# A change to a kernel

A Trainium2 kernel in raw Bass. Each change is traced through the code before it is run; then its result is given, and at the end why.

## The inputs

From the reference program:

~~~python
kernel_name = 'mk_conv_seq_d1_conv_nchw256_136b67'
_drawn_inputs = setup_inputs
def setup_inputs(seed: int = 0):
    np.random.seed(seed)
    _w = jnp.asarray
    def _rec_inputs():
        import jax
        import jax.numpy as jnp
        _gk = jax.random.key(seed)
        x = -0.0002928 + 1 * jax.random.normal(jax.random.fold_in(_gk, 1), (4, 256, 64, 64), jnp.float32)
        return x
    x = _rec_inputs()
    def _L0_conv_setup():
        import jax, jax.numpy as jnp
        import numpy as np
        B, C, H, W = (4, 256, 64, 64)
        CK = C // 8
        key = jax.random.key(seed)
        ks = jax.random.split(key, 9)
        s = 0.02
        return {'x': jax.random.normal(ks[0], (B, C, H, W), dtype=jnp.float32), 'Wq': jax.random.normal(ks[1], (CK, C), dtype=jnp.float32) * s, 'bq': jnp.zeros((CK,), dtype=jnp.float32), 'Wk': jax.random.normal(ks[2], (CK, C), dtype=jnp.float32) * s, 'bk': jnp.zeros((CK,), dtype=jnp.float32), 'Wv': jax.random.normal(ks[3], (C, C), dtype=jnp.float32) * s, 'bv': jnp.zeros((C,), dtype=jnp.float32), 'gamma': jnp.asarray(0.01, dtype=jnp.float32), 'Wf': jax.random.normal(ks[4], (C, 2 * C), dtype=jnp.float32) * s, 'bf': jnp.zeros((C,), dtype=jnp.float32)}
    _L0_conv_all = _L0_conv_setup()
    _L0_conv_in = {k: v for k, v in _L0_conv_all.items() if k in ('Wq', 'bq', 'Wk', 'bk', 'Wv', 'bv', 'gamma', 'Wf', 'bf', )}
    del _L0_conv_all
    return {
        "x": x,
        "L0_conv_Wq": _L0_conv_in["Wq"],
        "L0_conv_bq": _L0_conv_in["bq"],
        "L0_conv_Wk": _L0_conv_in["Wk"],
        "L0_conv_bk": _L0_conv_in["bk"],
        "L0_conv_Wv": _L0_conv_in["Wv"],
        "L0_conv_bv": _L0_conv_in["bv"],
        "L0_conv_gamma": _L0_conv_in["gamma"],
        "L0_conv_Wf": _L0_conv_in["Wf"],
        "L0_conv_bf": _L0_conv_in["bf"],
    }
def setup_inputs(seed=0):
    import zlib
    import numpy as np
    out = dict(_drawn_inputs(seed))
    spreads = {'L0_conv_bq': (0.0, 2.0),
     'L0_conv_bk': (0.0, 2.0),
     'L0_conv_bv': (0.0, 2.0),
     'L0_conv_bf': (0.0, 0.1)}
    factors = {'L0_conv_Wq': 25.934, 'L0_conv_Wk': 25.584, 'L0_conv_Wv': 25.517}
    for name, (base, spread) in spreads.items():
        noise = np.random.default_rng([zlib.crc32(name.encode()), seed]).standard_normal(out[name].shape)
        drawn = base * np.exp(spread * noise) if base else spread * noise
        out[name] = jnp.asarray(drawn.astype(out[name].dtype))
    for name, factor in factors.items():
        out[name] = (out[name] * factor).astype(out[name].dtype)
    return out
~~~

## The kernel

This version passes the check below. Parts that the changes do not touch are left out, as marked.

~~~python
import concourse.bass as bass
from concourse import mybir
from contextlib import ExitStack
F32 = mybir.dt.float32
F32R = mybir.dt.float32r
ALU = mybir.AluOpType
ACT = mybir.ActivationFunctionType
AX_X = mybir.AxisListType.X
P = 128
W = 512
def attention_conv(nc, x, wkqT, wv, wf1T, wf2T, vectors, out):
    IMAGES, C_IN, N = x.shape
    CK = wkqT.shape[1] // 2
    VECTORS = vectors.shape[1]
    KT = C_IN // P
    CHUNKS = N // W
    JT = N // P
    JC = W // P
    I = 256
    BLOCKS = N // I
    IT = I // P
    JQ = 4
    QUADS = JT // JQ
    STEPS = BLOCKS * QUADS
    SLOTS = 12
    AHEAD = 12
    HALVES = 2 * STEPS
    BANKS = 4
    CV = C_IN + 2
    LATE = CHUNKS - 2
    OUTS = 3
    R3 = 3 * CK
    SQ = 32
    GROUPS = P // SQ
    CT = C_IN // SQ
    LANDED = 16 * GROUPS
    SCALE = float(CK) ** -0.5
    assert C_IN == KT * P == 2 * P and R3 == 96 and CHUNKS == 8 and BLOCKS == 16 and QUADS == 8 and OUTS == 3
    BETWEEN = {2: 8, 3: 9, 4: 10, 5: 11}
    MADE = {q: k for k, q in enumerate((0, 1, 8, 2, 9, 3, 10, 4, 11, 5, 6, 7))}
    USES = [len(range(r, BLOCKS, OUTS)) for r in range(OUTS)]
    x_v = x.rearrange("b (k p) n -> b p k n", p=P)
    out_v = out.rearrange("b (c q) n -> b q c n", q=SQ)
    conv_d = nc.dram_tensor("conv_d", (IMAGES, C_IN, N), F32, kind="Internal").ap()
    conv_v = conv_d.rearrange("b (k p) n -> b p k n", p=P)
    conv_q = conv_d.rearrange("b (c q) n -> b q c n", q=SQ)
    with ExitStack() as ctx:
        def sb(name, shape, dt):
            return ctx.enter_context(nc.sbuf_tensor(name, shape, dt))
        def sem(name):
            return ctx.enter_context(nc.semaphore(name))
        keys = sb("keys", [R3, N], F32R)
        queries = sb("queries", [R3, N], F32R)
        val_hi = sb("val_hi", [P, JT, CV], F32R)
        val_lo = sb("val_lo", [P, JT, C_IN], F32R)
        raw = sb("raw", [P, SLOTS, JQ, I], F32)
        hi = sb("hi", [P, 2, JQ * I], F32R)
        lo = sb("lo", [P, 2, JQ * I], F32R)
        xf = sb("xf", [P, 2, KT, W], F32)
# ... lines 60 to 64 left out
        top_m = sb("top_m", [P, OUTS, I], F32)
# ... lines 66 to 79 left out
        kq_rest = sb("kq_rest", [P, W], F32)
        q_raw = sb("q_raw", [P, W], F32)
        bkkqq = sb("bkkqq", [P, 1], F32)
        vec = sb("vec", [P, VECTORS], F32)
        bias = sb("bias", [P, KT], F32)
        bv_c, bf_c, gam = vec[:, 0:KT], vec[:, KT:2 * KT], vec[:, 2 * KT:2 * KT + 1]
# ... lines 86 to 91 left out
        ps_s = ctx.enter_context(nc.psum_tensor("ps_s", [P, BANKS, 2, I], F32))
        ps_p = ctx.enter_context(nc.psum_tensor("ps_p", [P, 2, W], F32))
        ps_o = ctx.enter_context(nc.psum_tensor("ps_o", [P, 2, W], F32))
        wkq_loaded, wvf_loaded, wf2_loaded = sem("wkq_loaded"), sem("wvf_loaded"), sem("wf2_loaded")
        vec_loaded = sem("vec_loaded")
        wkq_hi_done, wf2_hi_done, wvf_hi_done = sem("wkq_hi_done"), sem("wf2_hi_done"), sem("wvf_hi_done")
        wkq_split, wf2_split, wvf_split = sem("wkq_split"), sem("wf2_split"), sem("wvf_split")
        wvf_ready, id_zeroed, id_made, ones_done = sem("wvf_ready"), sem("id_zeroed"), sem("id_made"), sem("ones_done")
        x_loaded = [sem(f"x_loaded{i}") for i in range(2)]
        x_hi_done, x_split = sem("x_hi_done"), sem("x_split")
        kq_ready, bkq_spread = sem("kq_ready"), sem("bkq_spread")
        k_rest_done, q_rest_done, k_copied, q_copied = sem("k_rest_done"), sem("q_rest_done"), sem("k_copied"), sem("q_copied")
        q_raw_done, q_rounded = sem("q_raw_done"), sem("q_rounded")
        kq_seen, wkq_zeroed = sem("kq_seen"), sem("wkq_zeroed")
        k_hi_done, q_hi_done, k_out, q_out = sem("k_hi_done"), sem("q_hi_done"), sem("k_out"), sem("q_out")
        conv_ready, conv_done = sem("conv_ready"), sem("conv_done")
# ... lines 108 to 113 left out
        m_done, sub0_half, sub0_done, hi0_half = sem("m_done"), sem("sub0_half"), sem("sub0_done"), sem("hi0_half")
        sub_done, hi_done, p_done, lo_done, pv_done = (
            sem("sub_done"), sem("hi_done"), sem("p_done"), sem("lo_done"), sem("pv_done"))
# ... lines 117 to 121 left out
        def span(c):
            return slice(c * W, (c + 1) * W)
        def snap(eng, value):
            return value if isinstance(value, int) else eng.snap(value)
        def store_piece(queue, b, n, i, g):
            at = n * I + i * P + g * SQ
            queue.dma_start(out_v[bass.ds(b, 1), :, :, at:at + SQ].rearrange("b q c n -> q (b c) n"),
                            result[g * SQ:(g + 1) * SQ, n % OUTS, :, i * SQ:(i + 1) * SQ]).then_inc(
                                stored[n % OUTS], 16)
        def images(eng, project, attend, finish_last):
            def project_image(b, first):
                for c in range(CHUNKS):
                    project(b, c, first)
            def attend_image(b, last_image):
                attend(b, 0, 0, last_image)
                with eng.Fori(0, 4) as t:
                    for k in range(1, 4):
                        attend(b, t * 3 + k, k % 3, last_image)
                for n in range(13, BLOCKS):
                    attend(b, n, n % 3, last_image)
# ... lines 142 to 149 left out
        def _(sp):
            def load_x(b, c):
                sp.dma_start(xf[:, c % 2], x_v[bass.ds(b, 1), :, :, span(c)].rearrange(
                    "b p k n -> p (b k) n")).then_inc(x_loaded[c % 2], 16)
            def store_conv(b, c):
                for ot in range(KT):
                    sp.wait_ge(conv_done, b * (2 * CHUNKS) + (2 * c + ot + 1))
                    sp.dma_start(conv_v[bass.ds(b, 1), :, ot, span(c)].rearrange("b p n -> p (b n)"),
                                 conv_st[:, ot]).then_inc(conv_stored[ot], 16)
            def load_conv(b, n):
                sp.wait_ge(stored[n % OUTS], b * (LANDED * IT * USES[n % OUTS]) + LANDED * IT * (n // OUTS + 1))
                for i in range(IT):
                    for g in range(GROUPS):
                        at = n * I + i * P + g * SQ
                        sp.dma_start(result[g * SQ:(g + 1) * SQ, n % OUTS, :, i * SQ:(i + 1) * SQ], conv_q[
                            bass.ds(b, 1), :, :, at:at + SQ].rearrange(
                            "b q c n -> q (b c) n")).then_inc(conv_loaded[n % OUTS], 16)
            def store(b, n):
                sp.wait_ge(finished, b * BLOCKS + (n + 1))
                for i in range(IT):
                    for g in range(GROUPS):
                        store_piece(sp, b, n, i, g)
            def store_last(b, n):
                for i in range(IT):
                    sp.wait_ge(half_finished, i + 1)
                    for g in range(GROUPS if i == 0 else GROUPS // 2):
                        store_piece(sp, b, n, i, g)
            def project_image(b, first):
                for c in range(CHUNKS):
                    if c + 2 < CHUNKS and (c > 0 or first):
                        sp.wait_ge(x_split, b * CHUNKS + (c + 1))
                        load_x(b, c + 2)
                    store_conv(b, c)
# ... lines 183 to 200 left out
                        load_conv(b, n + OUTS)
            for i in range(OUTS):
                sp.sem_inc(stored[i], LANDED * IT)
            load_x(0, 0)
            sp.dma_start(vec[:], vectors).then_inc(vec_loaded, 16)
            sp.dma_start(wf2_raw, wf2T.rearrange("(k p) n -> p k n", p=P)).then_inc(wf2_loaded, 16)
            sp.dma_start(wv_raw, wv.rearrange("(k p) n -> p k n", p=P)).then_inc(wvf_loaded, 16)
            sp.dma_start(wf1_raw, wf1T.rearrange("(k p) n -> p k n", p=P)).then_inc(wvf_loaded, 16)
            load_x(0, 1)
            project_image(0, True)
# ... lines 211 to 217 left out
        def _(pe):
# ... lines 219 to 230 left out
            def warm_up():
                pe.wait_ge(id_made, 1)
                for _ in range(12):
                    nc.tensor.matmul(ps_s[:, 0, 0, 0:P], ident[:], ident[:], start=True, stop=True)
            def product3(dst, a_hi, a_lo, b_hi, b_lo, halfway=None, hi_first=False):
                terms = [(a, b, k) for k in range(KT) for a, b in ((a_hi, b_hi), (a_hi, b_lo), (a_lo, b_hi))]
                if hi_first:
                    terms = ([(a, b_hi, k) for k in range(KT) for a in (a_hi, a_lo)]
                             + [(a_hi, b_lo, k) for k in range(KT)])
                for i, (a, b, k) in enumerate(terms):
                    if i == (KT * 2 if hi_first else len(terms) // 2) and halfway:
                        halfway()
                    last = nc.tensor.matmul(dst, a(k), b(k), start=(i == 0), stop=(i == len(terms) - 1))
                return last
            def x_hi(c):
                return hi[:, c % 2].rearrange("p (k n) -> p k n", k=KT)
            def x_lo(c):
                return lo[:, c % 2].rearrange("p (k n) -> p k n", k=KT)
            def scores(base, made, jq, n):
                for half in range(2):
                    h = 2 * made + half
                    if h >= BANKS:
                        pe.wait_ge(max_done, base + (h - BANKS + 1))
                    for jl in range(2):
                        j = jq * JQ + 2 * half + jl
                        last = nc.tensor.matmul(ps_s[:, h % BANKS, jl], keys[:, j * P:(j + 1) * P],
                                                queries[:, bass.ds(n * I, I)], start=True, stop=True)
                    last.then_inc(s_ready, 1)
            def project(b, c, first):
                C = snap(pe, b * CHUNKS + c)
                start = first and c == 0
                finishing = not first and c == 0
                last_chunk = c == CHUNKS - 1
                def project_kq(c, C):
                    pe.wait_ge(x_hi_done, C + 1)
                    for k in range(KT):
                        nc.tensor.matmul(ps_p[:, 0], wkq_both[:, k].rearrange("p u r c -> p (u r c)"), x_hi(c)[:, k, :],
                                         start=(k == 0), stop=False)
                    pe.wait_ge(x_split, C + 1)
                    for k in range(KT):
                        last = nc.tensor.matmul(ps_p[:, 0], wkq_high[:, k].rearrange("p u r c -> p (u r c)"),
                                                x_lo(c)[:, k, :], start=False, stop=(k == KT - 1))
                    last.then_inc(kq_ready, 1)
                def convolve(dst, ot, halfway=None):
                    product3(dst, lambda k: wf2_hi[:, k, ot * P:(ot + 1) * P],
                             lambda k: wf2_lo[:, k, ot * P:(ot + 1) * P],
                             lambda k: x_hi(c)[:, k, :], lambda k: x_lo(c)[:, k, :], halfway).then_inc(conv_ready, 1)
                def project_values(j):
                    if j % 2 == 0:
                        pe.wait_ge(v_free, C * 2 + (j // 2 + 1))
                    last = product3(ps_o[:, j // 2, (j % 2) * C_IN:(j % 2 + 1) * C_IN],
                                    lambda k: x_hi(c)[:, k, j * P:(j + 1) * P], lambda k: x_lo(c)[:, k, j * P:(j + 1) * P],
                                    lambda k: wvf_hi[:, k], lambda k: wvf_lo[:, k])
                    if j % 2:
                        last.then_inc(v_ready, 1)
                def early_scores(q):
                    scores(b * HALVES, MADE[q], q % QUADS, q // QUADS)
                if last_chunk:
                    pe.wait_ge(k_out, C + 1)
                    pe.wait_ge(k_copied, C + 1)
                    early_scores(c)
                    for j in range(JC):
                        project_values(j)
                    pe.wait_ge(q_raw_done, b * (CHUNKS - LATE) + (CHUNKS - LATE))
                    convolve(ps_p[:, 0], 0)
                    pe.wait_ge(conv_done, C * 2)
# ... lines 297 to 341 left out
            def attend(b, n, r, last_image):
                B = snap(pe, b * BLOCKS + n)
                Q = snap(pe, B * QUADS)
                H = snap(pe, Q * 2)
# ... lines 346 to 360 left out
                def values(t, i, v, p, width, opens, closes, tiles=range(JQ)):
                    for jl in tiles:
                        j = t * JQ + jl
                        last = nc.tensor.matmul(ps_o[:, i, 0:width], p[:, t % 2, jl * I + i * P:jl * I + (i + 1) * P],
                                                v[:, j, 0:width], start=opens and jl == 0, stop=closes and jl == JQ - 1,
                                                skip_group_check=True)
                    return last
                def lead(t, i):
                    if t == 0:
                        pe.wait_ge(o_scaled, B * IT + (i + 1 - IT))
                    values(t, i, val_hi, hi, CV, t == 0, False)
                    values(t, i, val_lo, hi, C_IN, False, False)
                def trail(t, i):
                    last = values(t, i, val_hi, lo, CV, False, t == QUADS - 1)
                    if i == IT - 1:
                        last.then_inc(pv_done, 1)
                    elif t == QUADS - 1:
                        last.then_inc(o_half_ready, 1)
                def lead_first():
                    pe.wait_ge(hi0_half, b + 1)
                    for two in (range(0, 2), range(2, JQ)):
                        if two[0]:
                            pe.wait_ge(hi_done, Q + 1)
                        for i in range(IT):
                            if two[0] == 0:
                                pe.wait_ge(v_free, b * (2 * CHUNKS) + (2 * CHUNKS + 1 + i))
                            values(0, i, val_hi, hi, CV, True, False, two)
                            values(0, i, val_lo, hi, C_IN, False, False, two)
                for t in range(QUADS):
                    if first and t == 2:
                        pe.wait_ge(q_out, b * CHUNKS + CHUNKS)
                        pe.wait_ge(q_copied, b * CHUNKS + CHUNKS)
                    if first and t == 0:
                        scores_ahead(t)
# ... lines 395 to 421 left out
        def _(act):
# ... lines 423 to 425 left out
            act.wait_ge(wkq_loaded, 16)
            nc.scalar.activation(wkq_high[:, :, :, 0], wkq_pair, ACT.Copy).then_inc(wkq_hi_done, 1)
            nc.scalar.activation(wkq_both[:, :, :, 0], wkq_pair, ACT.Copy).then_inc(wkq_hi_done, 1)
            def split_x(b, c):
                act.wait_ge(x_loaded[c % 2], b * (8 * CHUNKS) + 16 * (c // 2 + 1))
                nc.scalar.activation(hi[:, c % 2], xf[:, c % 2].rearrange("p k n -> p (k n)"),
                                     ACT.Copy).then_inc(x_hi_done, 1)
            def keep_scores(base, made, slot, folded=False):
                for half in range(2):
                    act.wait_ge(max_done if folded else s_ready, base + (2 * made + half + 1))
                    nc.scalar.activation(raw[:, slot, 2 * half:2 * half + 2], ps_s[:, (2 * made + half) % BANKS],
                                         ACT.Copy).then_inc(raw_done, 1)
            def project(b, c, first):
                C = snap(act, b * CHUNKS + c)
# ... lines 440 to 442 left out
                def kq_hi(c, C):
                    act.wait_ge(kq_ready, C + 1)
                    nc.scalar.activation(keys[0:CK, span(c)], ps_p[0:CK, 0], ACT.Identity,
                                         bias=bkkqq[0:CK]).then_inc(k_hi_done, 1)
                    if c < LATE:
                        nc.scalar.activation(queries[2 * CK:R3, span(c)], ps_p[2 * CK:R3, 0], ACT.Identity,
                                             bias=bkkqq[2 * CK:R3]).then_inc(q_hi_done, 1)
                    else:
                        act.wait_ge(q_out, C)
                        nc.scalar.activation(q_raw[2 * CK:P], ps_p[2 * CK:P, 0], ACT.Identity,
                                             bias=bkkqq[2 * CK:P]).then_inc(q_raw_done, 1)
                def conv_out(src, ot, C=C):
                    act.wait_ge(conv_ready, C * 2 + (ot + 1))
                    if not start:
                        act.wait_ge(conv_stored[ot], C * 16)
                    nc.scalar.activation(conv_st[:, ot], src, ACT.Identity, bias=bias[:, ot:ot + 1]).then_inc(conv_done, 1)
                def values_out(h):
                    act.wait_ge(v_ready, C * 2 + (h + 1))
                    nc.scalar.activation(val_hi[:, c * JC + 2 * h:c * JC + 2 * h + 2, 0:C_IN],
                                         ps_o[:, h].rearrange("p (j c) -> p j c", j=2), ACT.Copy).then_inc(v_hi_done, 1)
                def early_scores(q):
                    keep_scores(b * HALVES, MADE[q], q, last_chunk)
                if last_chunk:
# ... lines 466 to 472 left out
                    nc.scalar.activation(hi[:, 0, 0:2 * I], raw[:, 0, 0:2].rearrange("p j i -> p (j i)"), ACT.Exp,
                                         scale=SCALE).then_inc(hi0_half, 1)
                    act.wait_ge(sub0_done, b + 1)
                    nc.scalar.activation(hi[:, 0, 2 * I:4 * I], raw[:, 0, 2:4].rearrange("p j i -> p (j i)"), ACT.Exp,
                                         scale=SCALE).then_inc(hi_done, 1)
                    act.wait_ge(conv_done, C * 2 + 2)
                    exponential(b * STEPS, 0, 0)
                    return
                if start:
                    split_x(0, 0)
                    act.wait_ge(wf2_loaded, 16)
                    nc.scalar.activation(wf2_hi[:], wf2_raw, ACT.Copy).then_inc(wf2_hi_done, 1)
                    act.wait_ge(vec_loaded, 16)
                    act.wait_ge(bkq_spread, 1)
                kq_hi(c, C)
                if start:
                    act.wait_ge(wvf_ready, 1)
                    nc.scalar.activation(wvf_hi[:], ps_o[:, :, 0:C_IN], ACT.Copy, scale=gam).then_inc(wvf_hi_done, 1)
                    act.wait_ge(wvf_split, 1)
                if finishing:
                    act.wait_ge(pv_done, b * STEPS)
                elif not start:
# ... lines 495 to 501 left out
                if c == CHUNKS - 2:
                    kq_hi(c + 1, C + 1)
                    early_scores(c)
                else:
                    conv_out(ps_p[:, 1], 1)
                    early_scores(c)
            def exponential_hi(t, slot):
                nc.scalar.activation(hi[:, t % 2], raw[:, slot].rearrange("p j i -> p (j i)"), ACT.Exp,
                                     scale=SCALE).then_inc(hi_done, 1)
            def exponential(Q, t, slot):
                if not (isinstance(Q, int) and Q + t == 0):
                    act.wait_ge(lo_done, Q + t)
                nc.scalar.activation(ps_p[:].rearrange("p h n -> p (h n)"), raw[:, slot].rearrange("p j i -> p (j i)"),
                                     ACT.Exp, scale=SCALE).then_inc(p_done, 1)
            def attend(b, n, r, last_image):
                B = snap(act, b * BLOCKS + n)
                Q = snap(act, B * QUADS)
                H = snap(act, Q * 2)
# ... lines 520 to 534 left out
            def finish_last(b):
                act.wait_ge(half_finished, IT)
                for g in range(GROUPS // 2, GROUPS):
                    store_piece(act, b - 1, BLOCKS - 1, IT - 1, g)
            images(act, project, attend, finish_last)
        @block.vector
        def _(dve):
# ... lines 542 to 546 left out
            def spread_bkq():
                dve.wait_ge(vec_loaded, 16)
                nc.vector.memset(bkkqq[R3:P], 0.0)
                nc.vector.tensor_copy(bkkqq[0:CK], bkq[0:CK])
                last = nc.vector.tensor_copy(bkkqq[2 * CK:R3], bkq[CK:2 * CK])
                last.then_inc(bkq_spread, 1)
            def setup_wf2():
                dve.wait_ge(wf2_hi_done, 1)
                nc.vector.tensor_tensor(wf2_lo[:], wf2_raw, wf2_hi[:].bitcast(F32), ALU.subtract).then_inc(wf2_split, 1)
            def setup_values():
                dve.wait_ge(wvf_hi_done, 1)
                nc.vector.scalar_tensor_tensor(wvf_lo[:], ps_o[:, :, 0:C_IN], gam, wvf_hi[:].bitcast(F32),
                                               ALU.mult, ALU.subtract)
                nc.vector.scalar_tensor_tensor(bias[:], ps_s[:, 0, 0:KT, 0], gam, bf_c, ALU.mult, ALU.add).then_inc(wvf_split, 1)
            dve.sem_inc(v_free, 2)
            def split_x(C, c):
                dve.wait_ge(x_hi_done, C + 1)
                nc.vector.tensor_tensor(lo[:, c % 2], xf[:, c % 2].rearrange("p k n -> p (k n)"), hi[:, c % 2].bitcast(F32),
                                        ALU.subtract).then_inc(x_split, 1)
            def fold_scores(base, made, old, new, halves=(0, 1), at_once=False):
                for half in halves:
                    h = 2 * made + half
                    scores = ps_s[:, (2 * made + half) % BANKS]
                    dve.wait_ge(s_ready if at_once else raw_done, base + (h + 1))
                    if half == 0 and old is None:
                        nc.vector.tensor_copy(top[:, new], scores).then_inc(max_done, 1)
                    else:
                        dve.wait_ge(max_done, base + h)
                        nc.vector.tensor_tensor(top[:, new], scores, top[:, new if half else old],
                                                ALU.max).then_inc(max_done, 1)
            def reduce_top(folded):
                dve.wait_ge(max_done, folded)
                nc.vector.tensor_tensor(top_j[:], top[:, 0, 0], top[:, 0, 1], ALU.max).then_inc(top_j_done, 1)
            def turn_top(B):
                dve.wait_ge(top_j_done, B + 1)
                nc.vector.transpose(top_turned[:], top_j[:]).then_inc(top_t_done, 1)
            def reduce_turned(B):
                dve.wait_ge(top_t_done, B + 1)
                nc.vector.tensor_reduce(top_group[:].unsqueeze(2), top_turned[:].rearrange("p (u k) -> p u k", k=32), AX_X,
                                        ALU.max).then_inc(top_group_done, 1)
            def top_across(B):
                dve.wait_ge(top_group_done, B + 1)
                nc.vector.tensor_copy(top_over[:], top_group[P // 2:P]).then_inc(half_over, 1)
                dve.wait_ge(half_over, B + 1)
                nc.vector.tensor_tensor(top_half[:], top_group[0:P // 2], top_over[:], ALU.max).then_inc(half_done, 1)
                dve.wait_ge(half_done, B + 1)
                nc.vector.tensor_copy(top_over[0:32], top_half[32:64]).then_inc(quarter_over, 1)
                dve.wait_ge(quarter_over, B + 1)
                nc.vector.tensor_tensor(top_all[0:32], top_half[0:32], top_over[0:32], ALU.max).then_inc(quarter_done, 1)
                dve.wait_ge(quarter_done, B + 1)
                nc.vector.tensor_copy(top_all[32:64], top_all[0:32]).then_inc(half_filled, 1)
                dve.wait_ge(half_filled, B + 1)
                nc.vector.tensor_copy(top_all[64:P], top_all[0:64]).then_inc(top_all_done, 1)
            def spread_top(B, r):
                dve.wait_ge(top_all_done, B + 1)
                nc.vector.transpose(top_m[:, r], top_all[:].unsqueeze(2).broadcast_to((P, I // 32, 32))).then_inc(m_done, 1)
            def subtract_first(B):
                dve.wait_ge(m_done, B + 1)
                for half, done in enumerate((sub0_half, sub0_done)):
                    two = raw[:, 0, 2 * half:2 * half + 2]
                    nc.vector.tensor_tensor(two, two, top_m[:, 0].unsqueeze(1).broadcast_to((P, 2, I)),
                                            ALU.subtract).then_inc(done, 1)
            def split_p(Q, t):
                dve.wait_ge(p_done, Q + (t + 1))
                nc.vector.tensor_tensor(lo[:, t % 2], ps_p[:].rearrange("p h n -> p (h n)"), hi[:, t % 2].bitcast(F32),
                                        ALU.subtract).then_inc(lo_done, 1)
            def normalise(B, i, first=False):
                if i == 0:
                    dve.wait_ge(o_half_ready, B + 1)
                else:
                    dve.wait_ge(pv_done, B * QUADS + QUADS)
                nc.vector.reciprocal(inv[:, i:i + 1], ps_o[:, i, C_IN:C_IN + 1]).then_inc(inv_done, 1)
                dve.wait_ge(inv_done, B * IT + (i + 1))
                if i == 0 and not first:
                    dve.wait_ge(o_turned, B)
                nc.vector.tensor_scalar(o_norm[:, i], ps_o[:, i, 0:C_IN], inv[:, i:i + 1], None,
                                        ALU.mult).then_inc(o_scaled, 1)
            def turn_out(B):
                dve.wait_ge(o_scaled, (B + 1) * IT)
                nc.vector.transpose(o_turn[:], o_norm[:].rearrange("p i (c q) -> p c i q", q=SQ)).then_inc(o_turned, 1)
            def finish_image(b):
                normalise(b * BLOCKS - 1, 1)
                turn_out(b * BLOCKS - 1)
            def finish_tile(i):
                dve.wait_ge(o_scaled, IMAGES * BLOCKS * IT - IT + i + 1)
                nc.vector.transpose(o_turn[:, :, i], o_norm[:, i].rearrange("p (c q) -> p c q", q=SQ)).then_inc(half_turned, 1)
                dve.wait_ge(half_turned, i + 1)
                last = result[:, (BLOCKS - 1) % OUTS, :, i * SQ:(i + 1) * SQ]
                if i == 0:
                    dve.wait_ge(conv_loaded[0], IMAGES * (LANDED * IT * USES[0]))
                nc.vector.tensor_tensor(last, o_turn[:, :, i], last, ALU.add).then_inc(half_finished, 1)
            def finish_last(b):
                normalise(b * BLOCKS - 1, 1)
                finish_tile(1)
            def project(b, c, first):
                C = snap(dve, b * CHUNKS + c)
                start = first and c == 0
                finishing = not first and c == 0
                last_chunk = c == CHUNKS - 1
                def kq_lo(c, C):
                    dve.wait_ge(k_hi_done, C + 1)
                    nc.vector.scalar_tensor_tensor(kq_rest[CK:2 * CK], ps_p[0:CK, 0], bkkqq[0:CK],
                                                   keys[0:CK, span(c)].bitcast(F32), ALU.add,
                                                   ALU.subtract).then_inc(k_rest_done, 1)
                    dve.wait_ge(k_rest_done, C + 1)
                    nc.vector.tensor_tensor(keys[2 * CK:R3, span(c)], ps_p[CK:2 * CK, 0], kq_rest[CK:2 * CK],
                                            ALU.add).then_inc(k_out, 1)
                    if c >= LATE:
                        return
                    if c == 0 and not first:
                        dve.wait_ge(q_out, C)
                    dve.wait_ge(q_hi_done, b * LATE + (c + 1))
                    nc.vector.scalar_tensor_tensor(kq_rest[R3:P], ps_p[2 * CK:R3, 0], bkkqq[2 * CK:R3],
                                                   queries[2 * CK:R3, span(c)].bitcast(F32), ALU.add,
                                                   ALU.subtract).then_inc(q_rest_done, 1)
                    dve.wait_ge(q_rest_done, C + 1)
                    nc.vector.tensor_tensor(queries[CK:2 * CK, span(c)], ps_p[R3:P, 0], kq_rest[R3:P],
                                            ALU.add).then_inc(q_out, 1)
                def values_lo(h):
                    dve.wait_ge(v_hi_done, C * 2 + (h + 1))
                    j2 = slice(c * JC + 2 * h, c * JC + 2 * h + 2)
                    nc.vector.tensor_tensor(val_lo[:, j2, :], ps_o[:, h].rearrange("p (j c) -> p j c", j=2),
                                            val_hi[:, j2, 0:C_IN].bitcast(F32), ALU.subtract).then_inc(v_free, 1)
                def early_scores(q):
                    fold_scores(b * HALVES, MADE[q], None if q % QUADS == 0 else q // QUADS, q // QUADS,
                                at_once=last_chunk)
                if last_chunk:
# ... lines 674 to 676 left out
                    reduce_turned(b * BLOCKS)
                    top_across(b * BLOCKS)
                    spread_top(b * BLOCKS, 0)
                    subtract_first(b * BLOCKS)
                    values_lo(0)
                    values_lo(1)
                    split_p(b * STEPS, 0)
                    return
                if start:
                    spread_bkq()
                    split_x(0, 0)
                    setup_wf2()
                if finishing:
                    finish_image(b)
                kq_lo(c, C)
                if c == CHUNKS - 2:
                    split_x(C + 1, c + 1)
                if start:
                    setup_values()
                values_lo(0)
                values_lo(1)
                if c in BETWEEN:
# ... lines 699 to 702 left out
            def attend(b, n, r, last_image):
                B = snap(dve, b * BLOCKS + n)
                Q = snap(dve, B * QUADS)
                H = snap(dve, Q * 2)
# ... lines 707 to 739 left out
        def _(pool):
# ... lines 741 to 744 left out
            def subtract_top(r, slot):
                nc.gpsimd.tensor_tensor(raw[:, slot], raw[:, slot], top_m[:, r].unsqueeze(1).broadcast_to((P, JQ, I)),
                                        ALU.subtract).then_inc(sub_done, 1)
            def add_conv(B, r, loaded):
                pool.wait_ge(o_turned, B + 1)
                pool.wait_ge(conv_loaded[r], loaded)
                nc.gpsimd.tensor_tensor(result[:, r], o_turn[:].rearrange("p c i q -> p c (i q)"), result[:, r],
                                        ALU.add).then_inc(finished, 1)
            def finish_image(b):
                add_conv(b * BLOCKS - 1, 0, b * (LANDED * IT * USES[0]))
                pool.wait_ge(finished, b * BLOCKS)
            def project(b, c, first):
                if c == 0 and not first:
                    finish_image(b)
                C = snap(pool, b * CHUNKS + c)
                if c == CHUNKS - 1:
                    pool.wait_ge(q_out, C)
                elif c > 0:
                    pool.wait_ge(x_split, C + 1)
                pool.wait_ge(k_hi_done, C + 1)
                pool.sem_inc(kq_seen, 1)
                nc.gpsimd.tensor_copy(keys[CK:2 * CK, span(c)], keys[0:CK, span(c)]).then_inc(k_copied, 1)
                if c < LATE:
                    pool.wait_ge(q_hi_done, b * LATE + (c + 1))
                    pool.wait_ge(k_copied, C + 1)
                    pool.sem_inc(kq_seen, 1)
                    nc.gpsimd.tensor_copy(queries[0:CK, span(c)], queries[2 * CK:R3, span(c)]).then_inc(q_copied, 1)
                    pool.wait_ge(q_copied, C + 1)
                    pool.wait_ge(x_hi_done, C + 2)
                    nc.gpsimd.tensor_tensor(lo[:, (c + 1) % 2], xf[:, (c + 1) % 2].rearrange("p k n -> p (k n)"),
                                            hi[:, (c + 1) % 2].bitcast(F32), ALU.subtract).then_inc(x_split, 1)
                else:
                    L = snap(pool, b * (CHUNKS - LATE) + (c - LATE))
                    pool.wait_ge(k_copied, C + 1)
                    pool.wait_ge(q_raw_done, L + 1)
                    pool.sem_inc(kq_seen, 1)
                    nc.gpsimd.tensor_copy(queries[2 * CK:R3, span(c)], q_raw[2 * CK:R3]).then_inc(q_rounded, 1)
                    pool.wait_ge(q_rounded, L + 1)
                    pool.sem_inc(kq_seen, 1)
                    nc.gpsimd.tensor_copy(queries[0:CK, span(c)], queries[2 * CK:R3, span(c)]).then_inc(q_copied, 1)
                    pool.wait_ge(q_copied, C + 1)
                    pool.wait_ge(q_out, C)
                    nc.gpsimd.tensor_tensor(kq_rest[R3:P], q_raw[2 * CK:R3], queries[2 * CK:R3, span(c)].bitcast(F32),
                                            ALU.subtract).then_inc(q_rest_done, 1)
                    pool.wait_ge(q_rest_done, C + 1)
                    nc.gpsimd.tensor_tensor(queries[CK:2 * CK, span(c)], q_raw[R3:P], kq_rest[R3:P],
                                            ALU.add).then_inc(q_out, 1)
                if c == CHUNKS - 1:
                    pool.wait_ge(q_out, C + 1)
                    pool.wait_ge(sub0_done, b + 1)
                    pool.sem_inc(sub_done, 1)
                    subtract_top(0, 1)
            def attend(b, n, r, last_image):
                B = snap(pool, b * BLOCKS + n)
                last_block = isinstance(n, int) and n == BLOCKS - 1
                for t in range(QUADS):
# ... lines 801 to 804 left out
                        add_conv(B - 1, before, b * (LANDED * IT * USES[before]) + (use * (LANDED * IT) + LANDED * IT))
                    if t == QUADS - 3 and isinstance(n, int) and n == 0:
                        pool.wait_ge(raw_done, b * HALVES + 2 * AHEAD)
                    if t < QUADS - 2:
                        subtract_top(r, slot)
                    elif not last_block:
                        if t == QUADS - 2:
# ... lines 812 to 814 left out
def kernel(**inputs):
# ... lines 816 to 835 left out
    args = [nc.dram_tensor(name, a.shape, mybir.dt.from_np(a.dtype), kind="ExternalInput").ap()
            for name, a in arrays.items()]
    out = nc.dram_tensor("out", (images, c, h * w), F32, kind="ExternalOutput").ap()
# ... lines 839 to 842 left out
~~~

## The check

Each version is built for the chip and then run in the instruction-level simulator with its race detector on. The run must end, and the outputs must be finite and agree with the reference within bounds. A version can fail by a data race, a semaphore race, a deadlock, NaN or inf, wrong values, a read of memory that it has not written, or a refusal by the build. The simulator fills memory that was never written with NaN and refuses most reads of bytes that still belong to an earlier tile.

## Change 1, to the kernel above

~~~diff
--- before.py
+++ after.py
@@ -96,11 +96,15 @@
         vec_loaded = sem("vec_loaded")
         wkq_hi_done, wf2_hi_done, wvf_hi_done = sem("wkq_hi_done"), sem("wf2_hi_done"), sem("wvf_hi_done")
         wkq_split, wf2_split, wvf_split = sem("wkq_split"), sem("wf2_split"), sem("wvf_split")
+        bias_done = sem("bias_done")
         wvf_ready, id_zeroed, id_made, ones_done = sem("wvf_ready"), sem("id_zeroed"), sem("id_made"), sem("ones_done")
+        x0_loaded = [sem(f"x0_loaded{k}") for k in range(KT)]
+        x0_hi_half, x0_split = sem("x0_hi_half"), sem("x0_split")
         x_loaded = [sem(f"x_loaded{i}") for i in range(2)]
         x_hi_done, x_split = sem("x_hi_done"), sem("x_split")
         kq_ready, bkq_spread = sem("kq_ready"), sem("bkq_spread")
         k_rest_done, q_rest_done, k_copied, q_copied = sem("k_rest_done"), sem("q_rest_done"), sem("k_copied"), sem("q_copied")
+        k_doubled = sem("k_doubled")
         q_raw_done, q_rounded = sem("q_raw_done"), sem("q_rounded")
         kq_seen, wkq_zeroed = sem("kq_seen"), sem("wkq_zeroed")
         k_hi_done, q_hi_done, k_out, q_out = sem("k_hi_done"), sem("q_hi_done"), sem("k_out"), sem("q_out")
@@ -201,7 +205,9 @@
                         load_conv(b, n + OUTS)
             for i in range(OUTS):
                 sp.sem_inc(stored[i], LANDED * IT)
-            load_x(0, 0)
+            for k in range(KT):
+                sp.dma_start(xf[:, 0, k], x_v[0:1, :, k, 0:W].rearrange("b p n -> p (b n)")).then_inc(x0_loaded[k], 16)
+            sp.sem_inc(x_loaded[0], 16)
             sp.dma_start(vec[:], vectors).then_inc(vec_loaded, 16)
             sp.dma_start(wf2_raw, wf2T.rearrange("(k p) n -> p k n", p=P)).then_inc(wf2_loaded, 16)
             sp.dma_start(wv_raw, wv.rearrange("(k p) n -> p k n", p=P)).then_inc(wvf_loaded, 16)
@@ -262,12 +268,18 @@
                 finishing = not first and c == 0
                 last_chunk = c == CHUNKS - 1
                 def project_kq(c, C):
-                    pe.wait_ge(x_hi_done, C + 1)
                     for k in range(KT):
+                        if first and c == 0 and k == 0:
+                            pe.wait_ge(x0_hi_half, 1)
+                        else:
+                            pe.wait_ge(x_hi_done, C + 1)
                         nc.tensor.matmul(ps_p[:, 0], wkq_both[:, k].rearrange("p u r c -> p (u r c)"), x_hi(c)[:, k, :],
                                          start=(k == 0), stop=False)
-                    pe.wait_ge(x_split, C + 1)
                     for k in range(KT):
+                        if first and c == 0 and k == 0:
+                            pe.wait_ge(x0_split, 1)
+                        else:
+                            pe.wait_ge(x_split, C + 1)
                         last = nc.tensor.matmul(ps_p[:, 0], wkq_high[:, k].rearrange("p u r c -> p (u r c)"),
                                                 x_lo(c)[:, k, :], start=False, stop=(k == KT - 1))
                     last.then_inc(kq_ready, 1)
@@ -287,7 +299,7 @@
                     scores(b * HALVES, MADE[q], q % QUADS, q // QUADS)
                 if last_chunk:
                     pe.wait_ge(k_out, C + 1)
-                    pe.wait_ge(k_copied, C + 1)
+                    pe.wait_ge(k_doubled, b + 1)
                     early_scores(c)
                     for j in range(JC):
                         project_values(j)
@@ -387,7 +399,7 @@
                             values(0, i, val_hi, hi, CV, True, False, two)
                             values(0, i, val_lo, hi, C_IN, False, False, two)
                 for t in range(QUADS):
-                    if first and t == 2:
+                    if first and t == QUADS - 1:
                         pe.wait_ge(q_out, b * CHUNKS + CHUNKS)
                         pe.wait_ge(q_copied, b * CHUNKS + CHUNKS)
                     if first and t == 0:
@@ -426,6 +438,11 @@
             act.wait_ge(wkq_loaded, 16)
             nc.scalar.activation(wkq_high[:, :, :, 0], wkq_pair, ACT.Copy).then_inc(wkq_hi_done, 1)
             nc.scalar.activation(wkq_both[:, :, :, 0], wkq_pair, ACT.Copy).then_inc(wkq_hi_done, 1)
+            def split_first():
+                for k in range(KT):
+                    act.wait_ge(x0_loaded[k], 16)
+                    nc.scalar.activation(hi[:, 0, k * W:(k + 1) * W], xf[:, 0, k], ACT.Copy).then_inc(
+                        x0_hi_half if k == 0 else x_hi_done, 1)
             def split_x(b, c):
                 act.wait_ge(x_loaded[c % 2], b * (8 * CHUNKS) + 16 * (c // 2 + 1))
                 nc.scalar.activation(hi[:, c % 2], xf[:, c % 2].rearrange("p k n -> p (k n)"),
@@ -444,13 +461,20 @@
                     act.wait_ge(kq_ready, C + 1)
                     nc.scalar.activation(keys[0:CK, span(c)], ps_p[0:CK, 0], ACT.Identity,
                                          bias=bkkqq[0:CK]).then_inc(k_hi_done, 1)
+                    if c == CHUNKS - 1:
+                        act.wait_ge(k_hi_done, C + 1)
+                        nc.scalar.activation(keys[CK:2 * CK, span(c)], keys[0:CK, span(c)].bitcast(F32),
+                                             ACT.Copy).then_inc(k_doubled, 1)
+                        return
                     if c < LATE:
                         nc.scalar.activation(queries[2 * CK:R3, span(c)], ps_p[2 * CK:R3, 0], ACT.Identity,
                                              bias=bkkqq[2 * CK:R3]).then_inc(q_hi_done, 1)
                     else:
-                        act.wait_ge(q_out, C)
-                        nc.scalar.activation(q_raw[2 * CK:P], ps_p[2 * CK:P, 0], ACT.Identity,
-                                             bias=bkkqq[2 * CK:P]).then_inc(q_raw_done, 1)
+                        q_keep(c, C)
+                def q_keep(c, C):
+                    act.wait_ge(q_out, C)
+                    nc.scalar.activation(q_raw[2 * CK:P], ps_p[2 * CK:P, 0], ACT.Identity,
+                                         bias=bkkqq[2 * CK:P]).then_inc(q_raw_done, 1)
                 def conv_out(src, ot, C=C):
                     act.wait_ge(conv_ready, C * 2 + (ot + 1))
                     if not start:
@@ -479,7 +503,7 @@
                     exponential(b * STEPS, 0, 0)
                     return
                 if start:
-                    split_x(0, 0)
+                    split_first()
                     act.wait_ge(wf2_loaded, 16)
                     nc.scalar.activation(wf2_hi[:], wf2_raw, ACT.Copy).then_inc(wf2_hi_done, 1)
                     act.wait_ge(vec_loaded, 16)
@@ -488,7 +512,7 @@
                 if start:
                     act.wait_ge(wvf_ready, 1)
                     nc.scalar.activation(wvf_hi[:], ps_o[:, :, 0:C_IN], ACT.Copy, scale=gam).then_inc(wvf_hi_done, 1)
-                    act.wait_ge(wvf_split, 1)
+                    act.wait_ge(bias_done, 1)
                 if finishing:
                     act.wait_ge(pv_done, b * STEPS)
                 elif not start:
@@ -502,6 +526,7 @@
                 if c == CHUNKS - 2:
                     kq_hi(c + 1, C + 1)
                     early_scores(c)
+                    q_keep(c + 1, C + 1)
                 else:
                     conv_out(ps_p[:, 1], 1)
                     early_scores(c)
@@ -556,13 +581,19 @@
             def setup_values():
                 dve.wait_ge(wvf_hi_done, 1)
                 nc.vector.scalar_tensor_tensor(wvf_lo[:], ps_o[:, :, 0:C_IN], gam, wvf_hi[:].bitcast(F32),
-                                               ALU.mult, ALU.subtract)
-                nc.vector.scalar_tensor_tensor(bias[:], ps_s[:, 0, 0:KT, 0], gam, bf_c, ALU.mult, ALU.add).then_inc(wvf_split, 1)
+                                               ALU.mult, ALU.subtract).then_inc(wvf_split, 1)
+                nc.vector.scalar_tensor_tensor(bias[:], ps_s[:, 0, 0:KT, 0], gam, bf_c, ALU.mult,
+                                               ALU.add).then_inc(bias_done, 1)
             dve.sem_inc(v_free, 2)
             def split_x(C, c):
                 dve.wait_ge(x_hi_done, C + 1)
                 nc.vector.tensor_tensor(lo[:, c % 2], xf[:, c % 2].rearrange("p k n -> p (k n)"), hi[:, c % 2].bitcast(F32),
                                         ALU.subtract).then_inc(x_split, 1)
+            def split_first():
+                for k in range(KT):
+                    dve.wait_ge(x0_hi_half if k == 0 else x_hi_done, 1)
+                    nc.vector.tensor_tensor(lo[:, 0, k * W:(k + 1) * W], xf[:, 0, k], hi[:, 0, k * W:(k + 1) * W].bitcast(F32),
+                                            ALU.subtract).then_inc(x0_split if k == 0 else x_split, 1)
             def fold_scores(base, made, old, new, halves=(0, 1), at_once=False):
                 for half in halves:
                     h = 2 * made + half
@@ -600,12 +631,11 @@
             def spread_top(B, r):
                 dve.wait_ge(top_all_done, B + 1)
                 nc.vector.transpose(top_m[:, r], top_all[:].unsqueeze(2).broadcast_to((P, I // 32, 32))).then_inc(m_done, 1)
-            def subtract_first(B):
+            def subtract_first(B, half):
                 dve.wait_ge(m_done, B + 1)
-                for half, done in enumerate((sub0_half, sub0_done)):
-                    two = raw[:, 0, 2 * half:2 * half + 2]
-                    nc.vector.tensor_tensor(two, two, top_m[:, 0].unsqueeze(1).broadcast_to((P, 2, I)),
-                                            ALU.subtract).then_inc(done, 1)
+                two = raw[:, 0, 2 * half:2 * half + 2]
+                nc.vector.tensor_tensor(two, two, top_m[:, 0].unsqueeze(1).broadcast_to((P, 2, I)),
+                                        ALU.subtract).then_inc(sub0_done if half else sub0_half, 1)
             def split_p(Q, t):
                 dve.wait_ge(p_done, Q + (t + 1))
                 nc.vector.tensor_tensor(lo[:, t % 2], ps_p[:].rearrange("p h n -> p (h n)"), hi[:, t % 2].bitcast(F32),
@@ -644,6 +674,9 @@
                 finishing = not first and c == 0
                 last_chunk = c == CHUNKS - 1
                 def kq_lo(c, C):
+                    k_lo(c, C)
+                    q_lo(c, C)
+                def k_lo(c, C):
                     dve.wait_ge(k_hi_done, C + 1)
                     nc.vector.scalar_tensor_tensor(kq_rest[CK:2 * CK], ps_p[0:CK, 0], bkkqq[0:CK],
                                                    keys[0:CK, span(c)].bitcast(F32), ALU.add,
@@ -651,6 +684,7 @@
                     dve.wait_ge(k_rest_done, C + 1)
                     nc.vector.tensor_tensor(keys[2 * CK:R3, span(c)], ps_p[CK:2 * CK, 0], kq_rest[CK:2 * CK],
                                             ALU.add).then_inc(k_out, 1)
+                def q_lo(c, C):
                     if c >= LATE:
                         return
                     if c == 0 and not first:
@@ -677,22 +711,24 @@
                     reduce_turned(b * BLOCKS)
                     top_across(b * BLOCKS)
                     spread_top(b * BLOCKS, 0)
-                    subtract_first(b * BLOCKS)
+                    subtract_first(b * BLOCKS, 0)
                     values_lo(0)
                     values_lo(1)
+                    subtract_first(b * BLOCKS, 1)
                     split_p(b * STEPS, 0)
                     return
                 if start:
                     spread_bkq()
-                    split_x(0, 0)
+                    split_first()
                     setup_wf2()
                 if finishing:
                     finish_image(b)
-                kq_lo(c, C)
+                k_lo(c, C)
+                if start:
+                    setup_values()
+                q_lo(c, C)
                 if c == CHUNKS - 2:
                     split_x(C + 1, c + 1)
-                if start:
-                    setup_values()
                 values_lo(0)
                 values_lo(1)
                 if c in BETWEEN:
@@ -753,6 +789,22 @@
             def finish_image(b):
                 add_conv(b * BLOCKS - 1, 0, b * (LANDED * IT * USES[0]))
                 pool.wait_ge(finished, b * BLOCKS)
+            def late_queries(b, c):
+                C = snap(pool, b * CHUNKS + c)
+                L = snap(pool, b * (CHUNKS - LATE) + (c - LATE))
+                pool.wait_ge(q_raw_done, L + 1)
+                pool.sem_inc(kq_seen, 1)
+                nc.gpsimd.tensor_copy(queries[2 * CK:R3, span(c)], q_raw[2 * CK:R3]).then_inc(q_rounded, 1)
+                pool.wait_ge(q_rounded, L + 1)
+                pool.sem_inc(kq_seen, 1)
+                nc.gpsimd.tensor_copy(queries[0:CK, span(c)], queries[2 * CK:R3, span(c)]).then_inc(q_copied, 1)
+                pool.wait_ge(q_copied, C + 1)
+                pool.wait_ge(q_out, C)
+                nc.gpsimd.tensor_tensor(kq_rest[R3:P], q_raw[2 * CK:R3], queries[2 * CK:R3, span(c)].bitcast(F32),
+                                        ALU.subtract).then_inc(q_rest_done, 1)
+                pool.wait_ge(q_rest_done, C + 1)
+                nc.gpsimd.tensor_tensor(queries[CK:2 * CK, span(c)], q_raw[R3:P], kq_rest[R3:P],
+                                        ALU.add).then_inc(q_out, 1)
             def project(b, c, first):
                 if c == 0 and not first:
                     finish_image(b)
@@ -761,9 +813,12 @@
                     pool.wait_ge(q_out, C)
                 elif c > 0:
                     pool.wait_ge(x_split, C + 1)
-                pool.wait_ge(k_hi_done, C + 1)
-                pool.sem_inc(kq_seen, 1)
-                nc.gpsimd.tensor_copy(keys[CK:2 * CK, span(c)], keys[0:CK, span(c)]).then_inc(k_copied, 1)
+                if c < CHUNKS - 1:
+                    pool.wait_ge(k_hi_done, C + 1)
+                    pool.sem_inc(kq_seen, 1)
+                    nc.gpsimd.tensor_copy(keys[CK:2 * CK, span(c)], keys[0:CK, span(c)]).then_inc(k_copied, 1)
+                else:
+                    pool.sem_inc(k_copied, 1)
                 if c < LATE:
                     pool.wait_ge(q_hi_done, b * LATE + (c + 1))
                     pool.wait_ge(k_copied, C + 1)
@@ -773,24 +828,10 @@
                     pool.wait_ge(x_hi_done, C + 2)
                     nc.gpsimd.tensor_tensor(lo[:, (c + 1) % 2], xf[:, (c + 1) % 2].rearrange("p k n -> p (k n)"),
                                             hi[:, (c + 1) % 2].bitcast(F32), ALU.subtract).then_inc(x_split, 1)
-                else:
-                    L = snap(pool, b * (CHUNKS - LATE) + (c - LATE))
+                elif c < CHUNKS - 1:
                     pool.wait_ge(k_copied, C + 1)
-                    pool.wait_ge(q_raw_done, L + 1)
-                    pool.sem_inc(kq_seen, 1)
-                    nc.gpsimd.tensor_copy(queries[2 * CK:R3, span(c)], q_raw[2 * CK:R3]).then_inc(q_rounded, 1)
-                    pool.wait_ge(q_rounded, L + 1)
-                    pool.sem_inc(kq_seen, 1)
-                    nc.gpsimd.tensor_copy(queries[0:CK, span(c)], queries[2 * CK:R3, span(c)]).then_inc(q_copied, 1)
-                    pool.wait_ge(q_copied, C + 1)
-                    pool.wait_ge(q_out, C)
-                    nc.gpsimd.tensor_tensor(kq_rest[R3:P], q_raw[2 * CK:R3], queries[2 * CK:R3, span(c)].bitcast(F32),
-                                            ALU.subtract).then_inc(q_rest_done, 1)
-                    pool.wait_ge(q_rest_done, C + 1)
-                    nc.gpsimd.tensor_tensor(queries[CK:2 * CK, span(c)], q_raw[R3:P], kq_rest[R3:P],
-                                            ALU.add).then_inc(q_out, 1)
+                    late_queries(b, c)
                 if c == CHUNKS - 1:
-                    pool.wait_ge(q_out, C + 1)
                     pool.wait_ge(sub0_done, b + 1)
                     pool.sem_inc(sub_done, 1)
                     subtract_top(0, 1)
@@ -805,6 +846,10 @@
                         add_conv(B - 1, before, b * (LANDED * IT * USES[before]) + (use * (LANDED * IT) + LANDED * IT))
                     if t == QUADS - 3 and isinstance(n, int) and n == 0:
                         pool.wait_ge(raw_done, b * HALVES + 2 * AHEAD)
+                    if t == 3 and isinstance(n, int) and n == 0:
+                        pool.wait_ge(sub_done, B * QUADS + (t + 2))
+                        late_queries(b, CHUNKS - 1)
+                        pool.wait_ge(q_out, b * CHUNKS + CHUNKS)
                     if t < QUADS - 2:
                         subtract_top(r, slot)
                     elif not last_block:
~~~

### Trace

1. Hunks in order.
- Semaphores: `bias_done`, `x0_loaded[2]`, `x0_hi_half`, `x0_split` and `k_doubled` are added.
- SP: `load_x(0, 0)` becomes two DMAs into `xf[:, 0, k]`, plus `sp.sem_inc(x_loaded[0], 16)`.
- PE: `project_kq` waits per k. The last chunk waits `k_doubled` in place of `k_copied`. The `q_out`/`q_copied` wait moves from t == 2 to t == 7.
- ACT: `split_first`; a key doubling for chunk 7; `q_keep(7)` after `early_scores(6)`; `bias_done` in place of `wvf_split`.
- DVE: `wvf_split` moves to the `wvf_lo` instruction; `split_first`; `subtract_first` in two halves around `values_lo`; `kq_lo` cut in two, with `setup_values` between.
- Pool: `late_queries`; chunk 7 copies no keys and moves its query work to t == 3 of block 0.

2. Loading chunk 0. `x_v[0:1, :, k, 0:W]` has dims b, p, n and becomes [128, 512], the shape of `xf[:, 0, k]`. Each `x0_loaded[k]` gets one DMA and is waited at 16, so the full count is awaited, as the Trainium skill requires of a DMA semaphore. Does `x_loaded[0]` still count right? Chunks 0, 2, 4, 6 must give 64 per image. The `sem_inc` supplies the first 16 before any other DMA on it, so chunk 2 waits for 16*(2//2+1) = 32. `split_x` is the only printed wait on it, and its 16-wait for image 0 is gone with the call.

3. Splitting chunk 0. ACT k=0 writes `hi[:, 0, 0:512]` and increments `x0_hi_half`; k=1 writes 512:1024 and increments `x_hi_done` to 1. DVE k=0 waits `x0_hi_half`, k=1 waits `x_hi_done` >= 1. The widths add to 1024, the row of `hi`. PE takes `x0_hi_half`, `x_hi_done` >= 1, `x0_split`, `x_split` >= 1 before the four matmuls; each covers the slice its matmul reads.
SP reloads `xf[:, 0]` with chunk 2 after `x_split` >= 1. Could the DVE k=0 read still be open? The skill calls the Vector queue strict FIFO and says a next op does not start until the pipe empties, so k=1's completion covers k=0; both ACT reads precede their DVE halves by semaphore. Pool's `x_split` for chunk 1 follows `k_hi_done` >= 1, hence `kq_ready`, hence `x_split` >= 1, so the two incrementers are ordered.

4. `wvf_split` and `bias_done`. `wvf_split` no longer covers the DVE read of `ps_s[:, 0, 0:KT, 0]`. Can PE overwrite bank 0 of `ps_s` early? The first score half h=0 has no `max_done` wait. It does need `queries` of chunk 0 in all 96 rows, and rows CK:2CK come from `q_lo(0)`, which DVE now runs after the bias instruction, raising `q_out`. The PE wait itself stands in left-out lines; a read of those rows needs that increment. `ps_o` is safe for `project_values` once `wvf_lo` is done, and `wvf_split` still follows it. ACT's first use of `bias` is behind `bias_done`.

5. Does `q_lo(0)` behind `setup_values` close a cycle? `setup_values` waits `wvf_hi_done`, which ACT gives after `kq_hi(0)` and `wvf_ready`. `kq_hi(0)` raises both `k_hi_done` and `q_hi_done`, with no wait on `q_out`. `wvf_ready` comes from PE's left-out fold. The fold results lie in `ps_o` and `ps_s`, not in `ps_p`, so no printed line ties the fold to `q_out`. This stays a residual risk.

6. Key doubling. ACT writes `keys[0:32, span(7)]`, waits `k_hi_done` >= C+1, then copies to `keys[32:64, span(7)]` and raises `k_doubled`, once per image; PE waits b+1. ScalarE may read and write SBUF, the starts are 0 and 32, and the fp32 view into an F32R output is the form `hi` already uses. Old readers of those rows are PE matmuls, issued before the `kq_ready` matmul; matmuls complete in program order. Rows 64:96 come from `k_out`, still waited. Pool's replacing `sem_inc(k_copied, 1)` follows a completed `k_copied` wait from chunk 6, so counts stay 8 per image.

7. `q_keep(7)`. ACT at c=6 now runs `kq_hi(7)`, `early_scores(6)`, then `q_keep(7)`, which waits `q_out` >= 7 in image 0. Pool's `late_queries(6)` supplies it, after `q_raw_done` >= 1 from chunk 6's `kq_hi`. `early_scores(6)` waits `s_ready`, made by PE in c=6. PE's printed wait for `q_raw_done` >= 2 comes in the last chunk, after `early_scores(7)` and `project_values`, just before `convolve(ps_p[:, 0], 0)`. So bank 0 of `ps_p` keeps the queries until then. ACT reads partitions 64:128 there while DVE reads 0:64: different quadrants, which the skill measures as clean.

8. `subtract_first`. Half 1 now follows `values_lo(0)` and `values_lo(1)`, which need `v_hi_done`. If ACT ran `values_out` after its wait for `sub0_done`, a cycle would arise. After that wait the printed ACT lines hold one exponential, `conv_done` and `exponential`, then `return`; so the value copies lie earlier. PE's `project_values` do not depend on the subtraction. ACT's second exponential and Pool's `sub_done` increment both sit behind `sub0_done`.

9. Pool at block 0, t=3. `sub_done` within the image: 1 from `sem_inc`, 1 from `subtract_top(0, 1)`, then one for each of t=0, 1, 2, total 5. The wait is for t+2 = 5, so Pool waits only on work already issued. `late_queries(7)` in image 0: C = 7, L = 1; it waits `q_raw_done` >= 2 (ACT, c=6), `q_rounded` >= 2, `q_copied` >= 8, `q_out` >= 7, `q_rest_done` >= 8. Each has its producer in the preceding lines or in earlier chunks. The dropped `k_copied` wait served no operand here.

10. Who reads `queries[:, 3584:4096]` before it is written? Those columns are blocks 14 and 15. Twelve quads are made in projection; with `AHEAD` = 12, block 0's t=0..7 reaches quads 12..19, blocks 1 and 2, columns 256:768. `scores_ahead` is left out, so that reach rests on `AHEAD`. PE waits `q_out` >= 8 and `q_copied` >= 8 at t=7, long before block 14. Pool's t=3 needs nothing from PE's t=7, so the wait ends.

11. Reuse in the next image. DVE's `q_lo(0)` waits `q_out` >= C before writing `kq_rest[R3:P]`; `q_keep` waits `q_out` before writing `q_raw`. `q_rest_done` and `q_out` therefore pass from Pool to DVE in order.

12. Weighing. No printed line fails. The riskiest new access is the late write of chunk 7's queries, closed by PE's `q_out`/`q_copied` wait at t == 7. The bias read of `ps_s` is next, closed through `q_out`. What remains is the left-out PE order around the fold and at c=6. The forecast is that it passes.

Verdict before the run: it passes the check (chance of passing: 79 in 100).

### Result

The version passed the check. It also gave the right result on a Trainium2 chip.

## Why change 1 passed

A near version failed with a data race:

~~~text
PsumBankConflict: PSUM bank conflict (core 0): DVE READ(ps_p) and the earlier Activation READ(ps_p) both use PSUM bank 4, partitions 0-31, and nothing orders them: the earlier instruction is Activation instruction #78 and engine DVE is only synchronized with Activation instructions through #77.
Prior Instruction I-6819 : ACT Activation out=[dt.float32r@keys_set+134656:[[4096, 32], [1, 512]]] in=[dt.float32@ps_p_set:[[1024, 32], [1, 512]], dt.float32@bkkqq_set:[[1, 32], [1, 1]], 1, 0] func=ActivationFunctionType.Identity  update:S[k_doubled]++1
[cut]
~~~

From that version to this one:

~~~diff
--- before.py
+++ after.py
@@ -463,6 +463,7 @@
                                          bias=bkkqq[0:CK]).then_inc(k_hi_done, 1)
                     if c == CHUNKS - 1:
-                        nc.scalar.activation(keys[CK:2 * CK, span(c)], ps_p[0:CK, 0], ACT.Identity,
-                                             bias=bkkqq[0:CK]).then_inc(k_doubled, 1)
+                        act.wait_ge(k_hi_done, C + 1)
+                        nc.scalar.activation(keys[CK:2 * CK, span(c)], keys[0:CK, span(c)].bitcast(F32),
+                                             ACT.Copy).then_inc(k_doubled, 1)
                         return
                     if c < LATE:
~~~

The place that broke in the near version was the new key doubling for chunk 7. After `k_hi_done`, DVE's `k_lo` may read `ps_p[0:CK, 0]`. The only wait on ACT that `k_lo` makes before that read is `dve.wait_ge(k_hi_done, C + 1)`.

The near version made the second copy of the keys with another ACT read of `ps_p[0:CK, 0]`, issued after the instruction that raises `k_hi_done`. Nothing made DVE wait for it, since `k_doubled` goes to PE. The message names exactly this: Activation #78, updating `k_doubled`, reads `ps_p`, and DVE is synchronized only through #77. #77 is likely the `k_hi_done` activation, and the DVE read is likely the `scalar_tensor_tensor` in `k_lo`. Bank 4 is `ps_p[:, 0]`, because `ps_s` fills the four banks before it.

This version copies from `keys[0:CK, span(c)]` in SBUF, so ACT's last read of chunk 7's keys from partitions 0-31 of that bank is the one that raises `k_hi_done`. `act.wait_ge(k_hi_done, C + 1)` orders the new same-engine read after its write. ACT's later `q_keep` reads only `ps_p[2 * CK:P, 0]`, other quadrants than DVE's 0:64.

The deciding rule is in the message and in the Trainium skill: two engines on one PSUM bank and quadrant collide, reads against reads included.

The trace in hindsight. The forecast was right. Steps 6 and 7 together cover the deciding place: step 6 notes that the doubling copies from `keys`, and step 7 separates the quadrants of `ps_p`. Neither says that a doubling read from `ps_p` would meet DVE's read, so the main risk is closed without being named.

Step 3 is false in "a next op does not start until the pipe empties": the Trainium skill adds that a next op that is not held starts earlier.

Steps 4, 5 and 10 rested on left-out lines: PE's wait before the first scores, the fold, and `scores_ahead`. The clean run shows no deadlock and no race the detector saw there. The chip run gave the right result, which alone does not prove every ordering.

To carry over. When a change adds a second ACT read of a PSUM bank after the instruction whose semaphore releases another engine to the same bank and quadrant, check that the other engine waits for the added read too, or the added read for the other engine's access, or that the added read takes its data from SBUF behind its own wait.
